# A change to a kernel

A Trainium2 kernel in raw Bass. Each change is traced through the code before it is run; then its result is given, and at the end why.

## The inputs

The reference program's inputs, by name, type and shape:

~~~text
x: float32 [3125, 256]
src: int32 [50000]
dst: int32 [50000]
edge_attr_3: float32 [50000, 3]
L0_gnn_lin_src_w0: float32 [64, 64]
L0_gnn_lin_src_w1: float32 [64, 64]
L0_gnn_lin_dst_w0: float32 [64, 64]
L0_gnn_lin_dst_w1: float32 [64, 64]
L0_gnn_tp1_w00: float32 [64, 64]
L0_gnn_tp1_w11: float32 [64, 64]
L0_gnn_tp1_w01: float32 [64, 64]
L0_gnn_tp1_w10: float32 [64, 64]
L0_gnn_tp2_w00: float32 [64, 64]
L0_gnn_tp2_w11: float32 [64, 64]
L0_gnn_tp2_w01: float32 [64, 64]
L0_gnn_tp2_w10: float32 [64, 64]
L0_gnn_lin_hidden_w0: float32 [64, 64]
L0_gnn_lin_hidden_w1: float32 [64, 64]
L0_gnn_lin_scalar_w: float32 [64, 64]
L0_ffn_weight: float32 [256, 256]
L0_ffn_bias: float32 [256]
L1_gnn_Wq: float32 [256, 256]
L1_gnn_bq: float32 [256]
L1_gnn_Wk: float32 [256, 256]
L1_gnn_bk: float32 [256]
L1_gnn_Wv: float32 [256, 256]
L1_gnn_bv: float32 [256]
L1_ffn_gamma: float32 [256]
L1_ffn_beta: float32 [256]
L1_ffn_Wr: float32 [256, 8]
L1_ffn_br: float32 [8]
L1_ffn_W1: float32 [8, 256, 512]
L1_ffn_b1: float32 [8, 512]
L1_ffn_W2: float32 [8, 512, 256]
L1_ffn_b2: float32 [8, 256]
~~~

## The kernel

This version passes the check below. Parts that the changes do not touch are left out, as marked.

~~~python
import concourse.bass as bass
from concourse import mybir
from contextlib import ExitStack
F32 = mybir.dt.float32
BF16 = mybir.dt.bfloat16
I32 = mybir.dt.int32
U32 = mybir.dt.uint32
ALU = mybir.AluOpType
ACT = mybir.ActivationFunctionType
AX = mybir.AxisListType
P = 128
NODES = 3125
NT = 25
# ... lines 14 to 17 left out
ET = 400
EPAD = ET * P
GT = 4
NG = ET // GT
UN = 4
NI = NG // UN
STEPS = ET + NT - 1
SB = -(-STEPS // GT)
QUN = 10
RING = 32
T0W = 512
HEADS = 8
# ... lines 30 to 36 left out
def wait(e, sem, count):
    if not isinstance(count, int) or count > 0:
        e.wait_ge(sem, count)
def rolled(e, n, body, first=1, last=1):
    for i in range(first):
        body(i)
    with e.Fori(first, n - last) as i:
        body(i)
    for i in range(n - last, n):
        body(i)
def tile(t, i):
    if isinstance(i, int):
        return t[:, i, :]
    return t[:, bass.ds(i, 1), :].rearrange("p a w -> p (a w)")
def cols(t, i, w):
    return t[:, i:i + w] if isinstance(i, int) else t[:, bass.ds(i, w)]
def tiles(t, i, n):
    return t[:, i:i + n, :] if isinstance(i, int) else t[:, bass.ds(i, n), :]
# ... lines 55 to 58 left out
    def sb(self, name, shape, dt=F32):
        return self.ctx.enter_context(self.nc.sbuf_tensor(f"{self.tag}_{name}", shape, dt))
# ... lines 61 to 106 left out
def sort_edges(nc, d, k, flag):
    with ExitStack() as ctx:
# ... lines 109 to 123 left out
        scr = m.sb("scr", [P, 2])
        S = m.sem
        raw_in, keyed, tied, counted, ranked, made, staged, carried, put, back, own = (S(n) for n in (
            "raw_in", "keyed", "tied", "counted", "ranked", "made", "staged", "carried", "put", "back", "own"))
        with nc.Block() as block:
            @block.gpsimd
            def _(e):
                unsorted = e.value_load(flag[0:1, 0:1], min_val=0, max_val=EPAD)
                with e.If(unsorted > 0):
                    e.memset(scr[:, :], 0.0).then_inc(carried, 1)
# ... lines 134 to 139 left out
                    for c in range(SC):
                        wait(e, counted, c)
                        e.dma_start(raw[:, :], d["dst_flat"][0:1, c * SE:(c + 1) * SE].to_broadcast([P, SE])
# ... lines 143 to 146 left out
                    def scatter(t):
                        wait(e, put, t * 16)
                        e.wait_ge(carried, 2 * t + 1)
                        e.tensor_tensor(scr[:, 0:1], scr[:, 1:2], scr[:, 1:2], ALU.add).then_inc(carried, 1)
                        e.tensor_copy(row[:, :], tile(rows, t)).then_inc(staged, 1)
                        e.tensor_copy(at[:, :], cols(rank, t, 1)).then_inc(staged, 1)
                        e.wait_ge(staged, 2 * t + 2)
                        e.wait_ge(carried, 2 * t + 2)
                        e.tensor_tensor(scr[:, 0:1], scr[:, 1:2], scr[:, 1:2], ALU.add).then_inc(carried, 1)
# ... lines 156 to 165 left out
            def _(e):
                unsorted = e.value_load(flag[0:1, 0:1], min_val=0, max_val=EPAD)
                with e.If(unsorted > 0):
# ... lines 169 to 174 left out
                    link(e.scalar_tensor_tensor(key[:, :], k["dst_i"][:, :], 512.0, tcol[:, :], ALU.mult, ALU.add))
                    for c in range(SC):
                        e.wait_ge(raw_in, (c + 1) * 16)
                        e.wait_ge(made, c + 4)
                        e.scalar_tensor_tensor(keys[:, :], raw[:, :], 512.0, tno[:, :], ALU.mult, ALU.add).then_inc(keyed, 1)
# ... lines 180 to 187 left out
                        def tie(i, c=c):
                            e.wait_ge(tied, i + 1 + ET + c * (ET + SE // P))
                            e.scalar_tensor_tensor(junk2[:, :], cols(keys, i * P, P), cols(key, i + c * (SE // P), 1), tri[:, :],
                                                   ALU.is_equal, ALU.mult,
# ... lines 192 to 199 left out
                    link(e.tensor_copy(rows[:, :, 0:1], k["src_i"][:, :].unsqueeze(2)))
                    link(e.tensor_copy(rows[:, :, 1:2], k["dst_i"][:, :].unsqueeze(2)))
                    e.tensor_copy(rows[:, :, 2:5].bitcast(F32), k["attr"][:, :, :]).then_inc(ranked, 1)
                    e.wait_ge(back, 16 * SC)
                    link(e.tensor_copy(k["src_i"][:, :].unsqueeze(2), rows[:, :, 0:1]))
                    link(e.tensor_copy(k["dst_i"][:, :].unsqueeze(2), rows[:, :, 1:2]))
                    link(e.tensor_copy(k["attr"][:, :, :], rows[:, :, 2:5].bitcast(F32)))
def setup(nc, d, k):
    with ExitStack() as ctx:
# ... lines 209 to 243 left out
        with nc.Block() as block:
# ... lines 245 to 273 left out
            def _(e):
# ... lines 275 to 279 left out
                link(e.tensor_tensor(sq[:, :, :], attr[:, :, :], attr[:, :, :], ALU.mult))
# ... lines 281 to 286 left out
                link(e.reciprocal(inv[:, :], norm2[:, :]))
                link(e.tensor_tensor(k["r"][:, :, :], attr[:, :, :],
                                     inv[:, :].unsqueeze(2).to_broadcast([P, ET, 3]), ALU.mult))
                link(e.tensor_tensor(sq[:, :, :], k["r"][:, :, :], k["r"][:, :, :], ALU.mult))
# ... lines 291 to 298 left out
                e.tensor_copy(tbc[:, :, :], tcol[:, :].unsqueeze(2).to_broadcast([P, 4, P])).then_inc(walk, 1)
                e.wait_ge(walk_pe, 2)
                link(e.tensor_copy(walk_i[:, :], ps_e[0:1, :]))
                link(e.tensor_tensor(k["walk_n"][:, :], k["iota"][0:1, :], ps_e[0:1, :], ALU.subtract))
                link(e.tensor_single_scalar(k["walk_slot"][:, :], walk_i[:, :], RING - 1, ALU.bitwise_and))
                qr = QUN * GT
                assert all((t * 1639 >> 16) == t // qr for t in range(ET))
                link(e.tensor_single_scalar(walk_m[:, :], walk_i[:, :], 1639, ALU.mult))
# ... lines 307 to 310 left out
                link(e.scalar_tensor_tensor(by_block[:, 0:SB, 0:GT], steps(walk_d), -qr, steps(walk_i), ALU.mult, ALU.add))
                link(e.tensor_copy(by_block[:, 1:SB + 1, GT:2 * GT], steps(walk_i)))
# ... lines 313 to 321 left out
                link(e.scalar_tensor_tensor(k["dstep"][:, :], nbase[:, :], -float(P), ps_k[:, :], ALU.mult, ALU.add))
# ... lines 323 to 376 left out
def moments(nc, k, tag):
    with ExitStack() as ctx:
# ... lines 379 to 383 left out
        with nc.Block() as block:
            @block.vector
            def _(e):
# ... lines 387 to 397 left out
                e.reciprocal(k["rstd"][:, :], root[:, :]).then_inc(ve, 1)
# ... lines 399 to 402 left out
def nodes0(nc, d, k):
    with ExitStack() as ctx:
# ... lines 405 to 416 left out
                for j in range(2):
                    body(it * 2 + j, j, it)
            for i in range(22, NT):
                body(i, i % 2, i // 2)
        with nc.Block() as block:
            @block.vector
            def _(e):
                def body(i, j, it):
                    wait(e, stored[j], it * 16)
                    X = tile(k["X"], i)
                    mean = cols(k["mvf"], i * 2, 1)
                    rs = cols(k["rstd"], i, 1)
                    e.tensor_scalar(row[:, j, 0:64], X[:, 0:64], mean, rs, ALU.subtract, ALU.mult).then_inc(normed, 1)
                    e.tensor_scalar(row[:, j, 64:256].rearrange("p (m u) -> p u m", m=3),
                                    X[:, 64:256].rearrange("p (u m) -> p u m", m=3),
                                    mean, rs, ALU.subtract, ALU.mult).then_inc(normed, 1)
                    e.wait_ge(normed, i * 2 + 2)
                    e.tensor_tensor(X[:, 0:64], X[:, 0:64], row[:, j, 0:64], ALU.add)
                    e.tensor_tensor(X[:, 64:256].rearrange("p (u m) -> p u m", m=3),
                                    X[:, 64:256].rearrange("p (u m) -> p u m", m=3),
                                    row[:, j, 64:256].rearrange("p (m u) -> p u m", m=3), ALU.add).then_inc(added, 1)
                both(e, body)
            @block.tensor
            def _(e):
                def body(i, j, it):
                    e.wait_ge(normed, i * 2 + 2)
                    wait(e, t_sb, i - 1)
                    e.transpose(ps_t[:, j, 0:128], row[:, j, 64:192], k["ident"][:, :])
                    e.transpose(ps_t[0:64, j, 128:256], row[:, j, 192:256], k["ident"][:, :])
                    e.transpose(ps_t[0:64, j, 256:384], row[:, j, 0:64], k["ident"][:, :]).then_inc(t_ps, 1)
                    e.wait_ge(t_sb, i + 1)
                    wait(e, y_sb, i - 1)
                    e.matmul(ps_y[:, j, 0:128], tt[:, j, 0:128], k["blockww"][:, :], start=True, stop=True)
                    e.matmul(ps_y[:, j, 128:192], tt[0:64, j, 128:256], k["blockww"][0:64, 0:64], start=True, stop=True)
                    e.matmul(ps_y[:, j, 192:256], tt[0:64, j, 256:384], k["WQ"][:, :], start=True, stop=True).then_inc(y_ps, 1)
                both(e, body)
            @block.scalar
            def _(e):
                def body(i, j, it):
                    e.wait_ge(t_ps, i + 1)
                    wait(e, y_ps, i - 1)
                    e.activation(tt[:, j, 0:128], ps_t[:, j, 0:128], ACT.Copy)
                    e.activation(tt[0:64, j, 128:384], ps_t[0:64, j, 128:384], ACT.Copy).then_inc(t_sb, 1)
                    e.wait_ge(y_ps, i + 1)
                    e.wait_ge(normed, i * 2 + 2)
                    e.activation(row[:, j, 256:512], ps_y[:, j, 0:256], ACT.Copy).then_inc(y_sb, 1)
                both(e, body)
            @block.sync
            def _(e):
                def body(i, j, it):
                    e.wait_ge(y_sb, i + 1)
                    e.wait_ge(normed, i * 2 + 2)
                    src = row[:, j, :]
                    dst = table[i, :, :] if isinstance(i, int) else table[bass.ds(i, 1), :, :].rearrange("a p c -> (a p) c")
                    e.dma_start(dst, src).then_inc(stored[j], 16)
                both(e, body)
                e.wait_ge(stored[0], 13 * 16)
                e.wait_ge(stored[1], 12 * 16)
def walk_values(nc, e, k, name, blk):
    top, n = {"walk_n": (NT - 1, GT), "walk_slot": (RING - 1, GT), "walk_q": (ET - 1, 2 * GT)}[name]
    at = k[name][0:1, blk * n:blk * n + n] if isinstance(blk, int) else k[name][0:1, bass.ds(blk * n, n)]
    v = nc.values_load_multi_w_load_instructions(
        at, engines=(e.engine,), min_val=0, max_val=top, skip_runtime_bounds_check_because=WALK)[1]
    if name == "walk_q":
        return [nc.s_assert_within(x, 0, QUN * GT - 1, skip_runtime_bounds_check_because=WALK) for x in v[:GT]], v[GT:]
    return v
WALK = "the walk visits each edge tile and each node tile in order, in as many steps as it has"
# ... lines 484 to 490 stand in the diff
        e.wait_ge(carried, count + 1)
        e.tensor_tensor(scr[:, 0:1], scr[:, 1:2], scr[:, 1:2], ALU.add).then_inc(carried, 1)
    def body(it):
        for b in range(un):
            g = it * un + b
            for sem, count in used(g):
                wait(e, sem, count)
            wait(e, landed[b], it * 16 * GT * n)
            carry(2 * g)
            for _, index, stage, _ in tables:
                e.tensor_copy(stage[:, b, :], cols(index, g * GT, GT)).then_inc(staged, 1)
            e.wait_ge(staged, (g + 1) * n)
            carry(2 * g + 1)
            for j in range(GT):
                for table, _, stage, buffer in tables:
# ... lines 506 to 511 stand in the diff
        m = Mem(nc, ctx, "edges0")
        G = m.sb("G", [P, UN, GT, T0W])
# ... lines 514 to 520 stand in the diff
        mx = m.sb("mx", [P, GT])
        nm = m.sb("nm", [P, GT])
        ex = m.sb("ex", [P, GT, 64])
        en, zs, z, rz, enr = (m.sb(n, [P, GT]) for n in ("en", "zs", "z", "rz", "enr"))
# ... lines 525 to 530 stand in the diff
        ps_p = m.ps("ps_p", [P, GT * P])
        ps_s = m.ps("ps_s", [P, 512])
        ps_a = [m.ps(f"ps_a{i}", [P, 512]) for i in range(GT)]
        S = m.sem
# ... lines 535 to 565 stand in the diff
                    sc = ps_s[:, 0:GT * 64].rearrange("p (t c) -> p t c", t=GT)
                    e.tensor_reduce(mx[:, :], sc, AX.X, ALU.max).then_inc(mx_ok, 1)
                    e.wait_ge(mx_ok, g + 1)
# ... lines 569 to 608 stand in the diff
                def add(blk, j, n):
                    e.wait_ge(sum_ps, blk * GT + j + 1)
                    e.wait_ge(acc_ok, blk * GT + j + 1)
                    e.tensor_tensor(tile(acc, n), tile(acc, n), ps_a[j][:, 0:D], ALU.add).then_inc(acc_ok, 1)
# ... lines 613 to 644 stand in the diff
                def aggregate(blk, b, j, slot):
                    if j == 0:
                        e.wait_ge(hot_ok, blk + 1)
                        if not isinstance(blk, int) or blk < NG:
                            e.wait_ge(m1_ok, blk + 1)
# ... lines 650 to 657 stand in the diff
                        x = e.transpose(ps_x[:, t * P:(t + 1) * P], G[:, b, t, 0:128], k["ident"][:, :])
                    x.then_inc(xt_ps, 1)
# ... lines 660 to 666 stand in the diff
                    for t in range(GT):
# ... lines 668 to 675 stand in the diff
                    x.then_inc(p_ps, 1)
                def body(it, last=False):
# ... lines 678 to 695 stand in the diff
                body(NI - 1, last=True)
                for blk in range(NG - 1, SB):
                    slots = walk_values(nc, e, k, "walk_slot", blk)
                    for j in range(GT):
                        aggregate(blk, blk % UN, j, slots[j])
            @block.scalar
            def _(e):
                def front(g, b):
                    e.wait_ge(xt_ps, g + 1)
                    wait(e, p_ps, g - 1)
                    wait(e, h_ps, g - 1)
                    e.activation(XT[:, b % 2, :], ps_x[:, :], ACT.Copy).then_inc(xt_sb, 1)
                    e.wait_ge(h_ps, g + 1)
                    wait(e, sc_ps, g - 1)
# ... lines 710 to 728 stand in the diff
                    body(it)
                body(NI - 1, last=True)
def pairs(body, n=NT):
    def run(e):
        for i in range(2):
            body(i, i, 0)
        with e.Fori(1, n // 2 - 1) as it:
            for j in range(2):
                body(it * 2 + j, j, it)
        for i in range(2 * (n // 2 - 1), n):
            body(i, i % 2, i // 2)
    return run
def lns(nc, d, k):
    EPS = 1e-8
    with ExitStack() as ctx:
        m = Mem(nc, ctx, "lns")
        w = m.sb("w", [P, 2, D])
        wa = m.sb("wa", [P, 2, D])
        ws = m.sb("ws", [P, 2, D], BF16)
        bias = m.sb("bias", [P, D])
        xn = m.sb("xn", [P, 2, D])
        at = m.sb("at", [P, 2, D])
        ab = m.sb("ab", [P, 2, D])
        wabs = m.sb("wabs", [P, 2, D])
        st = m.sb("st", [P, 2, D], BF16)
        sg = m.sb("sg", [P, 2, D])
        o = m.sb("o", [P, 2, D])
        o2 = m.sb("o2", [P, 2, D])
        ps_t = [m.ps(f"ps_t{i}", [P, 512]) for i in range(2)]
        ps_m = [m.ps(f"ps_m{i}", [P, 512]) for i in range(2)]
        ps_g = [m.ps(f"ps_g{i}", [P, 512]) for i in range(2)]
        S = m.sem
        ab_ok, wabs_ok = S("ab_ok"), S("wabs_ok")
        loaded, wa_ok, ws_ok, xn_ok, t_ps, at_ok, st_ok, y_ps, g_ps, sg_ok, o_ok, o2_ok, x_ok = (S(n) for n in (
            "loaded", "wa_ok", "ws_ok", "xn_ok", "t_ps", "at_ok", "st_ok", "y_ps", "g_ps", "sg_ok", "o_ok", "o2_ok", "x_ok"))
        with nc.Block() as block:
            @block.sync
            def _(e):
                e.dma_start(w[:, :, :], d["lnsT"].rearrange("(c p) n -> p c n", p=P)).then_inc(loaded, 16)
                e.dma_start(bias[:, :], d["lns_b"].to_broadcast([P, D])).then_inc(loaded, 16)
            @block.gpsimd
            def _(e):
                e.wait_ge(loaded, 32)
                e.wait_ge(wabs_ok, 1)
                e.tensor_scalar_add(wa[:, :, :], wabs[:, :, :], EPS).then_inc(wa_ok, 1)
            @block.vector
            def _(e):
                e.wait_ge(loaded, 32)
                def norm(i, j):
                    wait(e, t_ps, i - 1)
                    e.tensor_scalar(xn[:, j, :], tile(k["X"], i), cols(k["mvf"], i * 2, 1), cols(k["rstd"], i, 1),
                                    ALU.subtract, ALU.mult).then_inc(xn_ok, 1)
                def body(i, j, it):
                    if not (isinstance(i, int) and i == NT - 1):
                        norm(i + 1, 1 - j)
                    e.wait_ge(ab_ok, i + 1)
                    wait(e, y_ps, i - 1)
                    e.tensor_scalar_add(at[:, j, :], ab[:, j, :], EPS).then_inc(at_ok, 1)
                    e.wait_ge(sg_ok, i + 1)
                    e.wait_ge(y_ps, i + 1)
                    wait(e, o2_ok, i - 1)
                    e.tensor_tensor(o[:, j, :], sg[:, j, :], ps_m[j][:, 0:D], ALU.mult).then_inc(o_ok, 1)
                    e.wait_ge(o_ok, i + 1)
                    wait(e, x_ok, i - 1)
                    e.tensor_tensor(o2[:, j, :], o[:, j, :], bias[:, :], ALU.add).then_inc(o2_ok, 1)
                    e.wait_ge(o2_ok, i + 1)
                    e.tensor_tensor(tile(k["X"], i), tile(k["X"], i), o2[:, j, :], ALU.add).then_inc(x_ok, 1)
# ... lines 796 to 834 left out
def qkv(nc, d, k):
    with ExitStack() as ctx:
# ... lines 837 to 844 left out
        S = m.sem
        loaded, xn_ok, t_ps, xt_ok, y_ps, row_ok = (S(n) for n in ("loaded", "xn_ok", "t_ps", "xt_ok", "y_ps", "row_ok"))
        stored = [S(f"stored{i}") for i in range(2)]
        with nc.Block() as block:
            @block.sync
            def _(e):
                e.dma_start(w[:, :, :], d["wqkv"].rearrange("(c p) n -> p c n", p=P)).then_inc(loaded, 16)
                e.dma_start(bias[:, :], d["bqkv"].to_broadcast([P, 768])).then_inc(loaded, 16)
                def body(i, j, it):
                    e.wait_ge(row_ok, i + 1)
                    for n, name in enumerate(("qtab", "vtab")):
                        t = d[name].rearrange("(n p) c -> n p c", p=P)
                        dst = t[i, :, :] if isinstance(i, int) else t[bass.ds(i, 1), :, :].rearrange("a p c -> (a p) c")
# ... lines 858 to 862 left out
            def _(e):
                def norm(i, j):
                    wait(e, t_ps, i - 1)
                    e.tensor_scalar(xn[:, j, :], tile(k["X"], i), cols(k["mvf"], i * 2, 1), cols(k["rstd"], i, 1),
                                    ALU.subtract, ALU.mult).then_inc(xn_ok, 1)
                def body(i, j, it):
                    if not (isinstance(i, int) and i == NT - 1):
# ... lines 870 to 902 left out
def scores(nc, d, k):
    with ExitStack() as ctx:
# ... lines 905 to 907 left out
        scr = m.sb("scr", [P, 2])
# ... lines 909 to 914 left out
        landed = [m.sem(f"landed{i}") for i in range(QUN)]
        staged, carried, hot_ok, t_ps, t_sb, k_ps, prod_ok, part_ok, s_ok = (m.sem(n) for n in (
            "staged", "carried", "hot_ok", "t_ps", "t_sb", "k_ps", "prod_ok", "part_ok", "s_ok"))
        assert QUN * GT - (NT - 1) >= (UN - 1) * GT
        def blocks(e, body):
# ... lines 920 to 922 left out
            rolled(e, NG // QUN, some)
            for blk in range(NG, SB):
                body(blk, blk % QUN, blk // QUN)
        with nc.Block() as block:
            @block.gpsimd
            def _(e):
                gathers(e, scr, carried, staged, landed,
                        [(d["qtab"], k["src_i"], sq, lambda b, j: Q[:, b * GT + j, :])],
                        lambda g: [(prod_ok, (g - UN + 1) * GT)] if not isinstance(g, int) or g >= QUN else [], un=QUN)
            @block.vector
            def _(e):
                e.memset(k["S"][:, :], 0.0).then_inc(s_ok, 1)
                def hots(blk, i):
                    wait(e, t_ps, blk - 1)
                    one_hots(e, k, hot[:, i, :, :], blk).then_inc(hot_ok, 1)
                def add(blk, i, j, t):
                    e.wait_ge(part_ok, blk + 1)
                    e.wait_ge(s_ok, blk * GT + j + 1)
                    s = k["S"][:, t * HEADS:(t + 1) * HEADS] if isinstance(t, int) else k["S"][:, bass.ds(t * HEADS, HEADS)]
                    e.tensor_tensor(s, s, part[:, i, j * HEADS:(j + 1) * HEADS], ALU.add).then_inc(s_ok, 1)
                def body(blk, b, it):
                    first = isinstance(blk, int) and blk == 0
                    slots, before = walk_values(nc, e, k, "walk_q", blk)
                    if not isinstance(blk, int) or blk < NG:
                        e.wait_ge(landed[b], (it + 1) * 16 * GT)
                    for j in range(GT):
                        e.wait_ge(k_ps, blk * GT + j + 1)
                        wait(e, part_ok, blk - 1)
                        e.tensor_tensor(prod[:, b % 2, j, :], tile(Q, slots[j]), ps_k[j][:, 0:D], ALU.mult).then_inc(prod_ok, 1)
                        if not first:
                            add(blk - 1, (b - 1) % 2, j, before[j])
                    if not isinstance(blk, int) or blk + 2 < SB:
                        hots(blk + 2, b % 2)
# ... lines 956 to 959 left out
                hots(0, 0)
                hots(1, 1)
                blocks(e, body)
                _, before = walk_values(nc, e, k, "walk_q", SB)
                for j in range(GT):
                    add(SB - 1, (SB - 1) % 2, j, before[j])
                e.wait_ge(s_ok, SB * GT + 1)
            @block.tensor
            def _(e):
# ... lines 969 to 974 left out
                def body(blk, b, it):
                    to = walk_values(nc, e, k, "walk_n", blk)
                    if not isinstance(blk, int) or blk + 1 < SB:
                        transposes(blk + 1, (b + 1) % 2)
                    for j in range(GT):
                        e.wait_ge(t_sb, blk + 1)
                        wait(e, prod_ok, (blk - 1) * GT + j + 1)
                        e.matmul(ps_k[j][:, 0:D], hotT[:, b % 2, j * P:(j + 1) * P], tile(k["K"], to[j]),
# ... lines 983 to 995 left out
def softmax_shift(nc, d, k):
    B = 1.0e38
    with ExitStack() as ctx:
        m = Mem(nc, ctx, "shift")
        ST = m.sb("ST", [P, CE])
        DT = m.sb("DT", [P, CE + 2])
# ... lines 1002 to 1019 left out
        ex_ok, back, back_ev, made = (m.sem(n) for n in ("ex_ok", "back", "back_ev", "made"))
        S4 = k["S"][:, :].rearrange("p (c j h) -> p j c h", c=CH, h=HEADS)
# ... lines 1022 to 1027 left out
        with nc.Block() as block:
            @block.tensor
            def _(e):
# ... lines 1031 to 1049 left out
                e.wait_ge(ex_ok, 1)
# ... lines 1051 to 1064 left out
            def _(e):
                e.activation(by4(D2), D4.unsqueeze(3).to_broadcast([P, CT, CH, HEADS]), ACT.Copy).then_inc(ordered, 1)
                for n, (a, j0, w) in enumerate(rounds):
                    to = DT[:, 1 + j0 * P:1 + (j0 + w) * P] if a == 0 else ST[:, j0 * P:(j0 + w) * P]
                    e.wait_ge(tr, n + 1)
                    e.activation(to, ps[n % 2][:, 0:w * P], ACT.Copy).then_inc(ev, 1)
                e.wait_ge(chain, 2)
                e.activation(F[:, :], R[:, :], ACT.Exp, scale=1.0 / HD ** 0.5).then_inc(ex_ok, 1)
# ... lines 1073 to 1077 left out
            def _(e):
# ... lines 1079 to 1097 left out
                link(e.tensor_scalar(pen[:, :], eq[:, :], -1.0, B, ALU.add, ALU.mult))
# ... lines 1099 to 1105 left out
                e.tensor_tensor(spread[:, :, :], ends[:, :].unsqueeze(2).to_broadcast([P, 4, CH]),
                                csel[:, :].unsqueeze(1).to_broadcast([P, 4, CH]), ALU.mult).then_inc(chain, 1)
# ... lines 1108 to 1117 left out
                link(e.tensor_tensor(pick[:, :, :], ps_e[:, 256:288].rearrange("p (a c) -> p a c", a=2),
                                     csel[:, :].unsqueeze(1).to_broadcast([P, 2, CH]), ALU.mult))
# ... lines 1120 to 1124 left out
def aggregate1(nc, d, k):
    A = D + HEADS
    with ExitStack() as ctx:
        m = Mem(nc, ctx, "agg1")
        V = m.sb("V", [P, UN, GT, D])
        stage = m.sb("stage", [P, UN, GT], I32)
        scr = m.sb("scr", [P, 2])
        ring = m.sb("ring", [P, RING, A])
        hot = m.sb("hot", [P, 2, GT, P])
        ps_a = [m.ps(f"ps_a{i}", [P, 512]) for i in range(4)]
        landed = [m.sem(f"landed{i}") for i in range(UN)]
        staged, carried, msg_ok, p_ok, hot_ok, sum_ps, acc_ok = (
            m.sem(n) for n in ("staged", "carried", "msg_ok", "p_ok", "hot_ok", "sum_ps", "acc_ok"))
        acc = k["acc1"]
        with nc.Block() as block:
            @block.gpsimd
            def _(e):
                gathers(e, scr, carried, staged, landed,
                        [(d["vtab"], k["src_i"], stage, lambda b, j: V[:, b, j, :])], lambda g: [(msg_ok, g - UN + 1)])
            @block.vector
            def _(e):
                e.memset(acc[:, :, :], 0.0).then_inc(acc_ok, 1)
                def hots(blk, b):
                    wait(e, sum_ps, blk * GT - GT)
                    one_hots(e, k, hot[:, b % 2, :, :], blk).then_inc(hot_ok, 1)
                def add(blk, j, n):
                    e.wait_ge(sum_ps, blk * GT + j + 1)
                    e.wait_ge(acc_ok, blk * GT + j + 1)
                    e.tensor_tensor(tile(acc, n), tile(acc, n), ps_a[j][:, 0:A], ALU.add).then_inc(acc_ok, 1)
                def body(it):
                    for b in range(UN):
                        g = it * UN + b
                        first = isinstance(g, int) and g == 0
                        if not first:
                            to = walk_values(nc, e, k, "walk_n", g - 1)
                        hots(g, b)
                        e.wait_ge(landed[b], (it + 1) * 16 * GT)
                        slot = (g % (RING // GT)) * GT
                        p = cols(k["S"], g * GT * HEADS, GT * HEADS).rearrange("p (t h) -> p t h", h=HEADS)
                        e.tensor_copy(tiles(ring, slot, GT)[:, :, D:A], p).then_inc(p_ok, 1)
                        e.tensor_tensor(tiles(ring, slot, GT)[:, :, 0:D].rearrange("p t (h c) -> p t h c", c=HD),
                                        V[:, b, :, :].rearrange("p t (h c) -> p t h c", c=HD),
                                        p.unsqueeze(3).to_broadcast([P, GT, HEADS, HD]), ALU.mult).then_inc(msg_ok, 1)
                        if not first:
                            for j in range(GT):
                                add(g - 1, j, to[j])
                rolled(e, NI, body)
                for blk in range(NG, SB + 1):
                    to = walk_values(nc, e, k, "walk_n", blk - 1)
                    if blk < SB:
                        hots(blk, blk)
                    for j in range(GT):
                        add(blk - 1, j, to[j])
                e.wait_ge(acc_ok, SB * GT + 1)
            @block.tensor
            def _(e):
                def block_of(blk, b):
                    slots = walk_values(nc, e, k, "walk_slot", blk)
                    for j in range(GT):
                        e.wait_ge(hot_ok, blk + 1)
                        if j == 0 and not (isinstance(blk, int) and blk >= NG):
# ... lines 1186 to 1188 left out
                        e.matmul(ps_a[j][:, 0:A], hot[:, b % 2, j, :], tile(ring, slots[j]), start=True, stop=True).then_inc(sum_ps, 1)
                def body(it):
                    for b in range(UN):
                        block_of(it * UN + b, b)
                rolled(e, NI, body)
                for blk in range(NG, SB):
                    block_of(blk, blk)
def add_acc1(nc, k):
    with ExitStack() as ctx:
        m = Mem(nc, ctx, "add1")
        z, rz = m.sb("z", [P, NT, HEADS]), m.sb("rz", [P, NT, HEADS])
        s = m.sem("s")
        acc = k["acc1"]
        with nc.Block() as block:
            @block.vector
            def _(e):
                e.tensor_scalar_max(z[:, :, :], acc[:, :, D:D + HEADS], 1e-16).then_inc(s, 1)
                e.wait_ge(s, 1)
                e.reciprocal(rz[:, :, :], z[:, :, :]).then_inc(s, 1)
                e.wait_ge(s, 2)
                v = acc[:, :, 0:D].rearrange("p n (h c) -> p n h c", c=HD)
                e.tensor_tensor(v, v, rz[:, :, :].unsqueeze(3).to_broadcast([P, NT, HEADS, HD]), ALU.mult).then_inc(s, 1)
                e.wait_ge(s, 3)
                e.tensor_tensor(k["X"][:, :, :], k["X"][:, :, :], acc[:, :, 0:D], ALU.add).then_inc(s, 1)
def route(nc, d, k):
    with ExitStack() as ctx:
# ... lines 1215 to 1230 left out
        S = m.sem
        loaded, xn_ok, t_ps, xt_ok, xc_ok, l_ps, lg_ok, top_ok, idx_ok, own, df_ok, ed_ok, wf_ok = (S(n) for n in (
            "loaded", "xn_ok", "t_ps", "xt_ok", "xc_ok", "l_ps", "lg_ok", "top_ok", "idx_ok", "own", "df_ok", "ed_ok", "wf_ok"))
        wt_ps, wt_ok, b_ps, x_ok = (S(n) for n in ("wt_ps", "wt_ok", "b_ps", "x_ok"))
        with nc.Block() as block:
            @block.sync
            def _(e):
# ... lines 1238 to 1240 left out
                e.dma_start(br[:, :], d["br"].to_broadcast([P, NE])).then_inc(loaded, 16)
# ... lines 1242 to 1245 left out
            def _(e):
                def norm(i, j):
                    wait(e, t_ps, i - 1)
                    e.tensor_scalar(xn[:, j, :], tile(k["X"], i), cols(k["mvf"], i * 2, 1), cols(k["rstd"], i, 1),
                                    ALU.subtract, ALU.mult).then_inc(xn_ok, 1)
                def body(i, j, it):
                    if not (isinstance(i, int) and i == NT - 1):
# ... lines 1253 to 1256 left out
                    for c in range(2):
                        e.tensor_scalar(xt[:, j, c * P:(c + 1) * P], ps_t[j][:, c * P:(c + 1) * P], gb[:, 0, c:c + 1],
                                        gb[:, 1, c:c + 1], ALU.mult, ALU.add).then_inc(xt_ok, 1)
# ... lines 1260 to 1280 left out
                link(e.reciprocal(w0[:, :], ep[:, :]))
                link(e.tensor_tensor(w1[:, :], ed[:, :], w0[:, :], ALU.mult))
                for r, w in enumerate((w0, w1)):
                    hit = one[:, r, :, :]
                    link(e.tensor_tensor(hit, k["iota"][:, 0:NE].unsqueeze(1).to_broadcast([P, NT, NE]),
                                         idf[:, :, r].unsqueeze(2).to_broadcast([P, NT, NE]), ALU.is_equal))
                    link(e.tensor_tensor(hit, hit, w[:, :].unsqueeze(2).to_broadcast([P, NT, NE]), ALU.mult))
# ... lines 1288 to 1329 left out
def experts(nc, d, k):
    with ExitStack() as ctx:
# ... lines 1332 to 1339 left out
        with nc.Block() as block:
# ... lines 1341 to 1376 left out
            def _(e):
                def body(b):
                    for x in range(NE):
                        n = b * NE + x
                        for t in range(BT):
# ... lines 1382 to 1386 left out
                            e.scalar_tensor_tensor(X, ps_y[r][:, 0:D], w, X, ALU.mult, ALU.add).then_inc(x_ok, 1)
                rolled(e, NB, body)
def rounds(e, up, down):
    up(0, 0)
    def body(b, last=False):
        for x in range(NE):
            if x < NE - 1:
                up(b, x + 1)
            elif not last:
# ... lines 1396 to 1400 left out
    body(NB - 1, last=True)
# ... lines 1402 to 1422 left out
def build(nc, d, stop=99):
    with ExitStack() as ctx:
        m = Mem(nc, ctx, "k")
        k = {}
        for name, shape, dt in (("X", [P, NT, D], F32), ("iota", [P, 512], F32), ("ident", [P, P], F32),
                                ("dst_f", [P, ET], F32), ("src_i", [P, ET], I32), ("dst_i", [P, ET], I32),
                                ("walk_n", [1, 512], I32), ("walk_slot", [1, 512], I32), ("walk_q", [1, (SB + 1) * 2 * GT], I32),
# ... lines 1430 to 1449 left out
        if stop > 2:
            k["w_in"] = m.sem("w_in")
            moments(nc, k, "mom2")
            with ExitStack() as c1:
                m1 = Mem(nc, c1, "l1")
                k["S"] = m1.sb("S", [P, ET * HEADS])
# ... lines 1456 to 1520 left out
~~~

## The check

Each version is built for the chip and then run in the instruction-level simulator with its race detector on. The run must end, and the outputs must be finite and agree with the reference within bounds. A version can fail by a data race, a semaphore race, a deadlock, NaN or inf, wrong values, a read of memory that it has not written, or a refusal by the build. The simulator fills memory that was never written with NaN and refuses most reads of bytes that still belong to an earlier tile.

## Change 1, to the kernel above

~~~diff
--- before.py
+++ after.py
@@ -484,7 +484,7 @@
 def one_hots(e, k, hot, blk):
     return e.tensor_tensor(hot, k["iota"][:, 0:P].unsqueeze(1).to_broadcast([P, GT, P]),
                            cols(k["dstep"], blk * GT, GT).unsqueeze(2).to_broadcast([P, GT, P]), ALU.is_equal)
-def gathers(e, scr, carried, staged, landed, tables, used, un=UN):
+def gathers(e, scr, carried, staged, landed, tables, used, un=UN, after=lambda g, b: None):
     e.memset(scr[:, :], 0.0).then_inc(carried, 1)
     n = len(tables)
     def carry(count):
@@ -506,6 +506,7 @@
                     e.indirect_dma_start(out=buffer(b, j), out_offset=None, in_=table,
                                          in_offset=bass.IndirectOffsetOnAxis(ap=stage[:, b, j:j + 1], axis=0)
                                          ).then_inc(landed[b], 16)
+            after(g, b)
     rolled(e, NG // un, body)
 def edges0(nc, d, k):
     with ExitStack() as ctx:
@@ -514,7 +515,7 @@
         stage = m.sb("stage", [P, UN, GT], I32)
         scr = m.sb("scr", [P, 2])
         ring = m.sb("ring", [P, RING, D])
-        xm = m.sb("xm", [P, GT, 3, 64])
+        xm = m.sb("xm", [P, 2, GT, 3, 64])
         xs = m.sb("xs", [P, GT, 64])
         XT = m.sb("XT", [P, 2, GT * P])
         HT = m.sb("HT", [P, 2, GT * P])
@@ -525,6 +526,7 @@
         rr = m.sb("rr", [P, GT, 3])
         o0 = m.sb("o0", [P, GT, 64])
         o1 = m.sb("o1", [P, GT, 3, 64])
+        ye = m.sb("ye", [P, GT, 192])
         hot = m.sb("hot", [P, 2, GT, P])
         ps_x = m.ps("ps_x", [P, GT * P])
         ps_h = m.ps("ps_h", [P, GT * P])
@@ -535,31 +537,35 @@
         landed = [S(f"landed{i}") for i in range(UN)]
         staged, xm_ok, xs_ok, xr_ok, xt_ps, xt_sb, h_ps, h_sb, p_ps, sc_ps = (S(n) for n in (
             "staged", "xm_ok", "xs_ok", "xr_ok", "xt_ps", "xt_sb", "h_ps", "h_sb", "p_ps", "sc_ps"))
-        mx_ok, nm_ok, ex_ok, en_ok, z_ok, rz_ok, enr_ok, rr_ok, o0_ok, o1_ok, m0_ok, m1_ok = (S(n) for n in (
-            "mx_ok", "nm_ok", "ex_ok", "en_ok", "z_ok", "rz_ok", "enr_ok", "rr_ok", "o0_ok", "o1_ok", "m0_ok", "m1_ok"))
+        mx_ok, nm_ok, ex_ok, en_ok, z_ok, rz_ok, enr_ok, rr_ok, o0_ok, uv_ok, m0_ok, m1_ok = (S(n) for n in (
+            "mx_ok", "nm_ok", "ex_ok", "en_ok", "z_ok", "rz_ok", "enr_ok", "rr_ok", "o0_ok", "uv_ok", "m0_ok", "m1_ok"))
         hot_ok, sum_ps, acc_ok, scr_ok = (S(n) for n in ("hot_ok", "sum_ps", "acc_ok", "scr_ok"))
         acc = k["acc0"]
         four = lambda t: t[:, 0:GT * P].rearrange("p (t c) -> p t c", t=GT)
         with nc.Block() as block:
             @block.gpsimd
             def _(e):
+                def direct(g, b):
+                    e.wait_ge(xm_ok, g + 1)
+                    wait(e, xr_ok, g)
+                    e.tensor_tensor(xs[:, :, :], xm[:, b % 2, :, 0, :], xm[:, b % 2, :, 1, :], ALU.add).then_inc(xs_ok, 1)
+                    e.wait_ge(xs_ok, g + 1)
+                    e.tensor_tensor(G[:, b, :, 64:128], xs[:, :, :], xm[:, b % 2, :, 2, :], ALU.add).then_inc(xr_ok, 1)
                 gathers(e, scr, scr_ok, staged, landed,
                         [(d["tab0"], k["src_i"], stage, lambda b, j: G[:, b, j, :])],
-                        lambda g: [(m1_ok, g - UN + 1), (xt_ps, g - UN + 1)])
+                        lambda g: [(uv_ok, g - UN + 1), (o0_ok, g - UN + 1), (xt_ps, g - UN + 1)],
+                        after=lambda g, b: None if isinstance(g, int) and g == 0 else direct(g - 1, (b - 1) % UN))
+                direct(NG - 1, (NG - 1) % UN)
             @block.vector
             def _(e):
                 e.memset(acc[:, :, :], 0.0).then_inc(acc_ok, 1)
                 e.wait_ge(acc_ok, 1)
-                def direct(g, b, it):
+                def turn(g, b, it):
                     e.wait_ge(landed[b], (it + 1) * 16 * GT)
                     x1 = G[:, b, :, 64:256].rearrange("p t (m u) -> p t m u", m=3)
                     r = tiles(k["r"], g * GT, GT).unsqueeze(3).to_broadcast([P, GT, 3, 64])
-                    wait(e, xr_ok, g)
-                    e.tensor_tensor(xm[:, :, :, :], x1, r, ALU.mult).then_inc(xm_ok, 1)
-                    e.wait_ge(xm_ok, g + 1)
-                    e.tensor_tensor(xs[:, :, :], xm[:, :, 0, :], xm[:, :, 1, :], ALU.add).then_inc(xs_ok, 1)
-                    e.wait_ge(xs_ok, g + 1)
-                    e.tensor_tensor(G[:, b, :, 64:128], xs[:, :, :], xm[:, :, 2, :], ALU.add).then_inc(xr_ok, 1)
+                    wait(e, xr_ok, g - 1)
+                    e.tensor_tensor(xm[:, b % 2, :, :, :], x1, r, ALU.mult).then_inc(xm_ok, 1)
                 def largest(g):
                     e.wait_ge(sc_ps, g + 1)
                     wait(e, nm_ok, g)
@@ -569,40 +575,41 @@
                     wait(e, en_ok, g)
                     wait(e, ex_ok, g)
                     e.tensor_scalar(nm[:, :], mx[:, :], -1.0, 0.0, ALU.mult, ALU.min).then_inc(nm_ok, 1)
-                def messages(g, b):
+                def weights(g, between):
+                    e.wait_ge(en_ok, g + 1)
+                    e.wait_ge(ex_ok, g + 1)
+                    wait(e, rz_ok, g)
+                    e.scalar_tensor_tensor(z[:, :], en[:, :], 192.0, zs[:, :], ALU.mult, ALU.add).then_inc(z_ok, 1)
+                    between()
+                    e.wait_ge(z_ok, g + 1)
+                    wait(e, m0_ok, g)
+                    e.reciprocal(rz[:, :], z[:, :]).then_inc(rz_ok, 1)
+                    e.wait_ge(rz_ok, g + 1)
+                    wait(e, uv_ok, g)
+                    e.tensor_tensor(enr[:, :], en[:, :], rz[:, :], ALU.mult).then_inc(enr_ok, 1)
+                    e.wait_ge(enr_ok, g + 1)
+                    e.tensor_tensor(rr[:, :, :], tiles(k["r"], g * GT, GT),
+                                    enr[:, :].unsqueeze(2).to_broadcast([P, GT, 3]), ALU.mult).then_inc(rr_ok, 1)
+                def slot_of(g):
+                    return (g % (RING // GT)) * GT
+                def scalar_sum(g, b):
                     e.wait_ge(p_ps, g + 1)
                     wait(e, m0_ok, g)
                     for i in range(GT):
                         x = e.scalar_tensor_tensor(o0[:, i, :], G[:, b, i, 448:512], cols(k["s2"], g * GT + i, 1),
                                                    four(ps_p)[:, i, 0:64], ALU.mult, ALU.add)
                     x.then_inc(o0_ok, 1)
-                    e.wait_ge(en_ok, g + 1)
-                    e.wait_ge(ex_ok, g + 1)
-                    wait(e, rz_ok, g)
-                    e.scalar_tensor_tensor(z[:, :], en[:, :], 192.0, zs[:, :], ALU.mult, ALU.add).then_inc(z_ok, 1)
-                    e.wait_ge(z_ok, g + 1)
-                    e.reciprocal(rz[:, :], z[:, :]).then_inc(rz_ok, 1)
+                def scalar_part(g, b):
+                    e.wait_ge(o0_ok, g + 1)
                     e.wait_ge(rz_ok, g + 1)
-                    wait(e, m1_ok, g)
-                    e.tensor_tensor(enr[:, :], en[:, :], rz[:, :], ALU.mult).then_inc(enr_ok, 1)
-                    slot = (g % (RING // GT)) * GT
-                    e.wait_ge(o0_ok, g + 1)
                     for i in range(GT):
-                        x = e.scalar_tensor_tensor(tile(ring, slot + i)[:, 0:64], o0[:, i, :], rz[:, i:i + 1], ex[:, i, :],
+                        x = e.scalar_tensor_tensor(tile(ring, slot_of(g) + i)[:, 0:64], o0[:, i, :], rz[:, i:i + 1], ex[:, i, :],
                                                    ALU.mult, ALU.mult)
-                        if i == 0:
-                            e.wait_ge(enr_ok, g + 1)
-                            e.tensor_tensor(rr[:, :, :], tiles(k["r"], g * GT, GT),
-                                            enr[:, :].unsqueeze(2).to_broadcast([P, GT, 3]), ALU.mult).then_inc(rr_ok, 1)
                     x.then_inc(m0_ok, 1)
-                    e.wait_ge(rr_ok, g + 1)
-                    e.tensor_tensor(o1[:, :, :, :], four(ps_p)[:, :, 64:128].unsqueeze(2).to_broadcast([P, GT, 3, 64]),
-                                    rr[:, :, :].unsqueeze(3).to_broadcast([P, GT, 3, 64]), ALU.mult).then_inc(o1_ok, 1)
-                    e.wait_ge(o1_ok, g + 1)
-                    for i in range(GT):
-                        x = e.scalar_tensor_tensor(tile(ring, slot + i)[:, 64:256], G[:, b, i, 256:448], enr[:, i:i + 1],
-                                                   o1[:, i, :, :].rearrange("p m u -> p (m u)"), ALU.mult, ALU.add)
-                    x.then_inc(m1_ok, 1)
+                def vector_part(g):
+                    e.wait_ge(uv_ok, g + 1)
+                    e.tensor_tensor(tiles(ring, slot_of(g), GT)[:, :, 64:256], ye[:, :, :],
+                                    o1[:, :, :, :].rearrange("p t m u -> p t (m u)"), ALU.add).then_inc(m1_ok, 1)
                 def hots(blk, b):
                     wait(e, sum_ps, (blk - 1) * GT)
                     one_hots(e, k, hot[:, b % 2, :, :], blk).then_inc(hot_ok, 1)
@@ -613,32 +620,32 @@
                 def body(it, last=False):
                     for b in range(UN):
                         g = it * UN + b
-                        end = last and b == UN - 1
-                        first = isinstance(g, int) and g == 0
-                        if not first:
-                            to = walk_values(nc, e, k, "walk_n", g - 1)
+                        fixed = isinstance(g, int)
+                        if not (fixed and g < 2):
+                            to = walk_values(nc, e, k, "walk_n", g - 2)
                         largest(g)
-                        if not end:
-                            direct(g + 1, (b + 1) % UN, it + 1 if b == UN - 1 else it)
-                        if not first:
-                            add(g - 1, 0, to[0])
-                            add(g - 1, 1, to[1])
-                        messages(g, b)
-                        if not first:
-                            add(g - 1, 2, to[2])
-                            add(g - 1, 3, to[3])
+                        if not (fixed and g < 2):
+                            for j in range(GT):
+                                add(g - 2, j, to[j])
+                        scalar_sum(g, b)
+                        weights(g, lambda: None if fixed and g == 0 else vector_part(g - 1))
+                        scalar_part(g, b)
+                        if not (last and b + 2 >= UN):
+                            turn(g + 2, (b + 2) % UN, it + 1 if b + 2 >= UN else it)
                         hots(g, b)
-                direct(0, 0, 0)
+                turn(0, 0, 0)
+                turn(1, 1, 0)
                 body(0)
                 with e.Fori(1, NI - 1) as it:
                     body(it)
                 body(NI - 1, last=True)
-                for blk in range(NG - 1, SB):
+                vector_part(NG - 1)
+                for blk in range(NG - 2, SB):
                     to = walk_values(nc, e, k, "walk_n", blk)
                     for j in range(GT):
                         add(blk, j, to[j])
-                    if blk + 1 < SB:
-                        hots(blk + 1, blk + 1)
+                    if blk + 2 < SB:
+                        hots(blk + 2, blk + 2)
                 e.wait_ge(acc_ok, SB * GT + 1)
             @block.tensor
             def _(e):
@@ -650,8 +657,7 @@
                             e.wait_ge(m0_ok, blk + 1)
                     wait(e, acc_ok, (blk - 1) * GT + j + 2)
                     e.matmul(ps_a[j][:, 0:D], hot[:, b % 2, j, :], tile(ring, slot), start=True, stop=True).then_inc(sum_ps, 1)
-                def front(g, b, between):
-                    between(0)
+                def scored(g, b):
                     e.wait_ge(xr_ok, g + 1)
                     wait(e, xt_sb, g)
                     for t in range(GT):
@@ -660,7 +666,6 @@
                     e.wait_ge(xt_sb, g + 1)
                     wait(e, h_sb, g)
                     e.matmul(ps_h[:, :], k["WH"][:, :], XT[:, b % 2, :], start=True, stop=True).then_inc(h_ps, 1)
-                    between(1)
                     e.wait_ge(h_sb, g + 1)
                     wait(e, mx_ok, g)
                     wait(e, ex_ok, g)
@@ -668,8 +673,9 @@
                         x = e.matmul(ps_s[:, t * 64:(t + 1) * 64], HT[:, b % 2, t * P:(t + 1) * P],
                                      k["LSC2"][:, :], start=True, stop=True)
                     x.then_inc(sc_ps, 1)
+                def products(g, b):
                     wait(e, o0_ok, g)
-                    wait(e, o1_ok, g)
+                    wait(e, uv_ok, g)
                     for t in range(GT):
                         x = e.matmul(ps_p[:, t * P:(t + 1) * P], XT[:, b % 2, t * P:(t + 1) * P], k["WO"][:, :],
                                      start=True, stop=True)
@@ -678,18 +684,18 @@
                     for b in range(UN):
                         g = it * UN + b
                         first = isinstance(g, int) and g == 0
+                        end = last and b == UN - 1
                         if not first:
                             slots = walk_values(nc, e, k, "walk_slot", g - 1)
-                        def between(h):
-                            if not first:
-                                for j in (2 * h, 2 * h + 1):
-                                    aggregate(g - 1, (b - 1) % UN, j, slots[j])
-                        if last and b == UN - 1:
-                            between(0)
-                            between(1)
-                        else:
-                            front(g + 1, (b + 1) % UN, between)
-                front(0, 0, lambda h: None)
+                        if not end:
+                            scored(g + 1, (b + 1) % UN)
+                        if not first:
+                            for j in range(GT):
+                                aggregate(g - 1, (b - 1) % UN, j, slots[j])
+                        if not end:
+                            products(g + 1, (b + 1) % UN)
+                scored(0, 0)
+                products(0, 0)
                 body(0)
                 with e.Fori(1, NI - 1) as it:
                     body(it)
@@ -710,19 +716,32 @@
                     e.activation(HT[:, b % 2, :], ps_h[:, :], ACT.Relu).then_inc(h_sb, 1)
                 def exps(g):
                     e.wait_ge(nm_ok, g + 1)
-                    wait(e, m1_ok, g)
                     wait(e, m0_ok, g)
+                    wait(e, z_ok, g)
+                    wait(e, enr_ok, g)
                     for t in range(GT):
                         x = e.activation(ex[:, t, :], ps_s[:, t * 64:(t + 1) * 64], ACT.Exp, bias=nm[:, t:t + 1],
                                          accum_out=zs[:, t:t + 1])
                     x.then_inc(ex_ok, 1)
                     e.activation(en[:, :], nm[:, :], ACT.Exp).then_inc(en_ok, 1)
+                def vectors(g, b):
+                    e.wait_ge(enr_ok, g + 1)
+                    wait(e, m1_ok, g)
+                    for t in range(GT):
+                        e.activation(ye[:, t, :], G[:, b, t, 256:448], ACT.Identity, scale=enr[:, t:t + 1])
+                    e.wait_ge(rr_ok, g + 1)
+                    e.wait_ge(o0_ok, g + 1)
+                    for t in range(GT):
+                        for c in range(3):
+                            x = e.activation(o1[:, t, c, :], four(ps_p)[:, t, 64:128], ACT.Identity, scale=rr[:, t, c:c + 1])
+                    x.then_inc(uv_ok, 1)
                 def body(it, last=False):
                     for b in range(UN):
                         g = it * UN + b
                         exps(g)
                         if not (last and b == UN - 1):
                             front(g + 1, (b + 1) % UN)
+                        vectors(g, b)
                 front(0, 0)
                 body(0)
                 with e.Fori(1, NI - 1) as it:
~~~

### Trace

1. Hunks in order.
 - `gathers` gains `after`, called once per group on the gpsimd queue.
 - `xm` is doubled to `[P, 2, GT, 3, 64]`; `ye [P, GT, 192]` is new; `o1_ok` becomes `uv_ok`.
 - `direct` (two adds into `xs` and `G[..,64:128]`) moves to gpsimd; the vector queue keeps the multiply as `turn`.
 - `messages` splits into `scalar_sum`, `weights`, `scalar_part` and `vector_part`; the vector loop adds block g-2 and turns g+2.
 - The tensor queue splits `front` into `scored` and `products`, with all four aggregates between.
 - The scalar queue gains `vectors`, writing `ye` and `o1`; `exps` changes its waits.

2. Constants: ET=400, GT=4, so NG=100, NI=25, STEPS=424, SB=106. Group g writes ring slots (g%8)*4 onward.

3. Gpsimd trips. At g=0 `after` does nothing. At g=1 gather 1 is issued, then `direct(0, 0)` waits `xm_ok>=1`. At g=4 gather 4 needs `uv_ok>=1`, `o0_ok>=1`, `xt_ps>=1`, then `direct(3, 3)` runs. In the rolled part b=0 gives (b-1)%4=3 and g-1=4it-1, which agree. The trailing `direct(NG - 1, 3)` covers group 99. So each group is done once, and `xr_ok` reaches 100.

4. Is a Pool-to-Pool dependence left open? The Trainium skill's GPSIMD page says consecutive Pool instructions are no barrier between cores. `xs` is read only after `e.wait_ge(xs_ok, g + 1)`, and rewritten only after `wait(e, xr_ok, g)`. Both operands are SBUF fp32, with no PSUM, so the engine may run them.

5. `xm` reuse: `turn(g)` writes half g%2 after `wait(e, xr_ok, g - 1)`, hence after `direct(g-2)` finished; its first add was already awaited through `xs_ok`. For g=0 and 1 the counts are -1 and 0, so no wait. The `G[..,64:128]` overwrite follows `xm_ok>=g+1`, so `turn` has read it.

6. Can a gather land on G still in use? Readers of slot b are `turn` and the transposes (columns 0:256), `scalar_sum` (448:512) and `ye` (256:448). Gather g+4 waits `xt_ps`, `o0_ok` and `uv_ok` at g+1. `xt_ps` follows `xr_ok`, which follows `xm_ok`, so `turn` and `direct` are covered. In `vectors` the `uv_ok` increment sits on the last `o1` activation, after the `ye` activations; the skill's PSUM page calls the ScalarE queue strict FIFO. All readers are fenced.

7. First reads of G: `turn` waits `landed[b] >= (it+1)*64`. For `turn(g+2)` at b=2, the pair is (0, it+1); at b=1, (3, it). Scalar reads of G follow `enr_ok`, incremented on the vector queue after that wait; tensor reads follow `xr_ok`. No reader precedes the landing.

8. Small buffers on the vector side.
 - `z` waits `rz_ok>=g`; its inputs wait `en_ok` and `ex_ok` at g+1.
 - `rz` waits `m0_ok>=g` for `scalar_part(g-1)`; the earlier `enr` reader was awaited by `enr_ok`.
 - `enr` waits `uv_ok>=g`, which covers `ye(g-1)`, and through `rr_ok` the earlier `rr` multiply.
 - `rr` is written after that same `uv_ok` wait, so scalar reads of the old `rr` are over.
 - `o0` waits `m0_ok>=g`; `scalar_part` waits `o0_ok` and `rz_ok`.

9. Scalar side. `exps(g)` rewrites `ex` after `m0_ok>=g`, `zs` after `z_ok>=g`, and `en` after both `z_ok` and `enr_ok` at g. Those replace the removed `m1_ok` wait fully. `vectors(g)` rewrites `ye` and `o1` after `m1_ok>=g`, which marks `vector_part(g-1)`. The `rr` read follows `rr_ok>=g+1`.

10. PSUM banks. `ps_p` is read by the vector engine in `scalar_sum` and by the scalar engine in `vectors`; the skill's PSUM page says even two reads collide. `e.wait_ge(o0_ok, g + 1)` stands before the scalar read, and `products(g+1)` waits `o0_ok` and `uv_ok` at g+1. `ps_s` passes from reduce to `exps` through `nm_ok`, then to the tensor engine through `mx_ok` and `ex_ok`. The `ps_a` waits are unaltered, one bank per j. No bank has two owners.

11. XT is still used by `products`, now later. `front(g)` rewrites half g%2 after `wait(e, p_ps, g - 1)`, meaning `products(g-2)` is complete. HT waits `sc_ps>=g-1`.

12. Is there a cycle? Take middle trip g=10.
 - Vector: `largest(10)` needs `sc_ps=11`, from tensor trip 9. The adds of block 8 need aggregate(8), also tensor trip 9, which needs `m1_ok>=9` (vector_part(8), vector trip 9) and adds of block 7 (vector trip 9).
 - `scalar_sum(10)` needs `products(10)`, the end of tensor trip 9; that needs `uv_ok>=10`, from `vectors(9)`, fed by vector trip 9's `enr` and `rr`.
 - `weights(10)` needs `exps(10)`, next on scalar after `vectors(9)`; then `vector_part(9)` finds `uv_ok>=10`.
 - `turn(12)` needs gather 12, which needs `uv_ok>=9`, and `direct(10)`, behind gather 11.
 - Tensor trip 10: `scored(11)` needs `direct(11)`, behind gather 12, plus `front(11)`, which follows `exps(10)`. Aggregate(9) needs `m1_ok>=10` and adds of block 8, both in vector trip 10 before any wait on tensor trip 10.
 Every arrow points earlier, so the steady loop advances.

13. Start and end. `turn(0)` and `turn(1)` need gathers 0 and 1 only, both ahead of `direct(0)`. Vector trips 0 and 1 skip adds; trip 2 adds block 0, from tensor trip 1. At g=98 and 99 the guard skips turns. `vector_part(99)` follows; then blocks 98 to 105 are added, with `hots(100)` to `hots(105)`. The add of 98 comes from tensor trip 99; the add of 99 uses `hots(99)` from trip 99. `hots(100)` waits `sum_ps>=396`, reached by aggregate(98), and precedes aggregate(100). `acc_ok` ends at 1+424, matching `SB * GT + 1`.

14. Does delaying adds to g-2 break ring reuse? Step s pairs an edge and a node tile whose indices sum to s, with node at most 24. `scalar_part(g)` overwrites group g-8, whose last use is step 4(g-8)+3+24 = 4g-5, in block g-2. The add `add(g-2, 3)` has already waited `sum_ps` to the end of block g-2. Aggregate(g-1), possibly running, starts at edge 4g-28, group g-7. The margin is exactly sufficient; `vector_part(g-1)` overwrites group g-9, looser still.

15. Arithmetic: formerly G*enr + P*rr; now `ye` = G*enr, `o1` = P*rr, summed. Columns 256:448 and the (m u) order match. `Identity` takes a `[P,1]` scale, legal on ScalarE. `ye` is fully written over four t, `o1` over twelve calls. SBUF grows by 3072+3072 bytes per partition, against about 208 KiB; the full total is in lines left out.

16. Weighing: no open race, cycle or stale read was found. The riskiest new access is the ring overwrite in `scalar_part(g)` with adds now two blocks behind; `add(g - 2, j, to[j])`, placed before it, closes it with `sum_ps`. Next is the shared `ps_p` read, closed by `e.wait_ge(o0_ok, g + 1)`. Some doubt stays over unseen space. The forecast is a pass.

Verdict before the run: it passes the check (chance of passing: 87 in 100).

### Result

The version passed the check.

## Why change 1 passed

A near version failed with a data race:

~~~text
PsumBankConflict: PSUM bank conflict (core 0): Activation READ(edges0_ps_p) and the earlier DVE READ(edges0_ps_p) both use PSUM bank 2, partitions 0-31, and nothing orders them: the earlier instruction is DVE instruction #218 and engine Activation is only synchronized with DVE instructions through #214.
[cut]
~~~

From that version to this one:

~~~diff
--- before.py
+++ after.py
@@ -593,5 +593,5 @@
                 def slot_of(g):
                     return (g % (RING // GT)) * GT
-                def scalar_part(g, b):
+                def scalar_sum(g, b):
                     e.wait_ge(p_ps, g + 1)
                     wait(e, m0_ok, g)
@@ -600,4 +600,5 @@
                                                    four(ps_p)[:, i, 0:64], ALU.mult, ALU.add)
                     x.then_inc(o0_ok, 1)
+                def scalar_part(g, b):
                     e.wait_ge(o0_ok, g + 1)
                     e.wait_ge(rz_ok, g + 1)
@@ -627,4 +628,5 @@
                             for j in range(GT):
                                 add(g - 2, j, to[j])
+                        scalar_sum(g, b)
                         weights(g, lambda: None if fixed and g == 0 else vector_part(g - 1))
                         scalar_part(g, b)
@@ -729,5 +731,5 @@
                         e.activation(ye[:, t, :], G[:, b, t, 256:448], ACT.Identity, scale=enr[:, t:t + 1])
                     e.wait_ge(rr_ok, g + 1)
-                    e.wait_ge(p_ps, g + 1)
+                    e.wait_ge(o0_ok, g + 1)
                     for t in range(GT):
                         for c in range(3):
~~~

The easiest place to break is `ps_p`. `scalar_sum` on the vector engine reads columns 0 to 64 of each tile, and `vectors` on the scalar engine reads columns 64 to 128, all in one bank. The PSUM page states the rule: two engines may not access one bank and quadrant at once, reads against reads and disjoint columns included.

Here `e.wait_ge(o0_ok, g + 1)` stands before the scalar reads. `o0_ok` is raised by the last of the four vector reads.

The near version waited there on `p_ps`, which shows only that the matmuls are done. Its other waits, `enr_ok`, `rr_ok` and `m1_ok` for the group before, are raised inside `weights`, which there ran before the `ps_p` reads. That fits the message: Activation is synchronized through DVE #214, likely the `rr` multiply, while #218 is likely the fourth of the `o0` operations. The move of `scalar_sum` ahead of `weights` puts those reads earlier. The new wait alone, without the move, was not run; by the code it already orders the pair.

The next matmuls into the bank wait on both readers, by `wait(e, o0_ok, g)` and `wait(e, uv_ok, g)`. In the kernel before the change both reads were on the vector queue, so no second reading engine existed.

By the page a collision would raise an error on the chip; the pass itself shows nothing there.

The trace in hindsight. The forecast was right. Step 10 decided it: it named both readers of `ps_p` and quoted the `o0_ok` wait that orders them. Step 16 ranked the ring overwrite above that read, though the near version broke on the read. The ring count of step 14 holds on recount: last use at step 4g-5, in block g-2, whose `sum_ps` has been awaited.

Step 15 left the SBUF total open because of left-out lines; the pass shows that the build has room. The pass also shows that the cycle check of step 12 held in the simulator.

To carry over. When part of the work on a PSUM tile moves to a second engine, check that the new reader's waits cover the other engine's last access to that bank, since waiting for the matmul alone leaves the two reads unordered.
